# A change to a kernel

A Trainium2 kernel in raw Bass. Each change is traced through the code before it is run; then its result is given, and at the end why.

## The inputs

The reference program's inputs, by name, type and shape:

~~~text
x: float32 [4, 256, 256]
ctx_768: float32 [4, 4096, 192]
L0_xattn_Wq: float32 [256, 1024]
L0_xattn_Wk: float32 [192, 1024]
L0_xattn_Wv: float32 [192, 1024]
L0_xattn_Wo: float32 [1024, 256]
L0_xattn_bo: float32 [256]
L0_attn_q_w: float32 [256, 256]
L0_attn_k_w: float32 [256, 256]
L0_attn_v_w: float32 [256, 256]
L0_attn_Wq: float32 [16, 16, 16]
L0_attn_Wk: float32 [16, 16, 16]
L0_attn_g_w: float32 [256, 256]
L0_attn_g_b: float32 [256]
L0_attn_base_decay_logits: float32 [16, 16]
L0_attn_out_w: float32 [256, 256]
L0_attn_out_b: float32 [256]
L0_attn_ln_g: float32 [256]
L0_attn_ln_b: float32 [256]
L0_ffn_gate_w: float32 [8, 256]
L0_ffn_w1: float32 [8, 256, 256]
L0_ffn_b1: float32 [8, 256]
L0_ffn_w2: float32 [8, 256, 256]
L0_ffn_b2: float32 [8, 256]
L0_ffn_w3: float32 [8, 256, 256]
L0_ffn_b3: float32 [8, 256]
L0_ffn_sw1: float32 [512, 256]
L0_ffn_sw2: float32 [512, 256]
L0_ffn_sw3: float32 [256, 512]
~~~

## The kernel

This version passes the check below. Parts that the changes do not touch are left out, as marked.

~~~python
import concourse.bass as bass
from concourse import mybir
from contextlib import ExitStack
import math
F32 = mybir.dt.float32
F32R = mybir.dt.float32r
ALU = mybir.AluOpType
ACT = mybir.ActivationFunctionType
AX = mybir.AxisListType
P = 128
DM = 256
ROWS = 256
RT = ROWS // P
# ... lines 14 to 16 left out
DH = 64
CH = 512
# ... lines 19 to 23 left out
def cross_attention(nc, nb, top, d):
    ctx = ExitStack()
    with ctx:
        def sb(name, shape, dt=F32):
            return ctx.enter_context(nc.sbuf_tensor(name, shape, dt))
        def sem(name):
            return ctx.enter_context(nc.semaphore(name))
        x1, ident = top["x1"], top["ident"]
        NR = nb * RT
        PAIRS = nb * HEADS // 2
        C = sb("C", [P, 6, KEYS // 2], F32R)
        craw = sb("craw", [P, 3, CH])
        KH = sb("KH", [P, 2, NC, CH], F32R)
        KL = sb("KL", [P, 2, NC, CH], F32R)
        V = sb("V", [P, NC * KT, QH * DH])
        PR = sb("PR", [P, 3, 2, 2, ROWS])
        acc = sb("acc", [P, 2, 2, ROWS])
        accf = sb("accf", [P, 2, ROWS])
        wk = sb("wk", [P, 2, 6, P], F32R)
        wv = sb("wv", [P, 6, QH * DH], F32R)
# ... lines 44 to 47 left out
        amx = sb("amx", [P, 2, RT, NC])
        nmx = sb("nmx", [P, 2 * RT])
        diag = sb("diag", [P, 2 * RT, P], F32R)
# ... lines 51 to 54 left out
        zero = sb("zero", [P, 1])
        warm = sb("warm", [P, 1])
        xnT = sb("xnT_sb", [P, 2, ROWS])
        bo = acc[:, 0, 0, :]
        st6, mv, rs = sb("st6", [P, NR, 6]), sb("mv", [P, NR, 2]), sb("rs", [P, NR])
        half = lambda h: slice(h * DH, h * DH + DH)
        pr_flat = PR[:, :, :, :, :].rearrange("p a h k n -> p (a h k n)")
        nm_flat = NM[:, :, :].rearrange("p h n -> p (h n)")
        xin = PR[:, :, :, :, :].rearrange("p a h k n -> p (a h k) n")[:, 0:NR, :]
        raw = V[:, :, :].rearrange("p a n -> p (a n)")
        rawk, rawv = raw[:, 2048:4096], raw[:, 6144:8192]
        raw0k = nm_flat[:, 0:3 * P].rearrange("p (t m) -> p t m", t=3)
        raw0v = pr_flat[:, 2048:2048 + 3 * QH * DH].rearrange("p (t m) -> p t m", t=3)
        xnT_of = lambda b: (xnT[:, :, :] if b == 0 else pr_flat[:, 1536 + 512 * b:2048 + 512 * b].rearrange("p (t n) -> p t n", t=2)
                            if b < 3 else nm_flat.rearrange("p (t n) -> p t n", t=2))
        kh = KH[:, 1, :, :].rearrange("p (s c) n -> p s (c n)", s=2)
        kl = KL[:, 1, :, :].rearrange("p (s c) n -> p s (c n)", s=2)
        craw1 = raw[:, 4608:6144].rearrange("p (t n) -> p t n", t=3)
        ps = ctx.enter_context(nc.psum_tensor("ps1", [P, 8, 512], F32))
        psN, psQ, psL, psX, psB, psO = ps[:, 4, :], ps[:, 5, 0:ROWS], ps[:, 7, ROWS:2 * ROWS], ps[:, 6, :], ps[:, 6, :], ps[:, 7, 0:ROWS]
        psG = ps[:, 4:6, :]
        score_bank = lambda t, hf: 2 * ((t + hf) % 2)
        low_bank = lambda t: ps[:, 5 if t % NC == 0 else score_bank(t, 0), :]
# ... lines 78 to 83 stand in the diff
        craw_in = [sem(f"craw_in{i}") for i in range(2)]
        chi, cready = sem("chi"), sem("cready")
        wk_in = [sem(f"wk_in{i}") for i in range(2)]
        wq_in = [sem(f"wq_in{i}") for i in range(2)]
        wo_in = [sem(f"wo_in{i}") for i in range(2)]
        wv_in = sem("wv_in")
        k_ps, k_hi, k_lo = sem("k_ps"), sem("k_hi"), sem("k_lo")
        v_ps, v_sb = sem("v_ps"), sem("v_sb")
        g_ps, g_max = sem("g_ps"), sem("g_max")
        seeded, seeded_h1, s_ps, p_ready, pv_done = sem("seeded"), sem("seeded_h1"), sem("s_ps"), sem("p_ready"), sem("pv_done")
        acc_done, fold_done = sem("acc_done"), sem("fold_done")
        q_ps, q_hi, q_ready = sem("q_ps"), sem("q_hi"), sem("q_ready")
        m_ready, m_diag, nm_ps, nm_sb = sem("m_ready"), sem("m_diag"), sem("nm_ps"), sem("nm_sb")
        o_sb, l_ps, l_sb, rl_ready, ot_ready = sem("o_sb"), sem("l_ps"), sem("l_sb"), sem("rl_ready"), sem("ot_ready")
        out_ps, x_added = sem("out_ps"), sem("x_added")
        ln = norm_sems(sem, "n1")
# ... lines 100 to 110 left out
        FIRST_ROUNDS = {1: (None, 0), 2: (1, 2), 3: (3, None), 4: (None, 4), 5: (5, 6), 6: (7, 8), 7: (9, 10), 8: (11, 12), 9: (13, 14)}
        NORMED = [range(RT), range(RT, NR)]
        REFRESH = {1: 0, 3: 1, 5: 2, 7: 3}
        k_num = lambda it, job: 8 * it + 4 * job[1] + job[2]
        v_num = lambda it, job: 8 * it + job[1]
        def has_job(t, final):
            return not (final and t >= NEXT_QUAD)
        def loops(quad):
            for it in range(nb * NG):
                b, g = it // NG, it % NG
                quad(it, b, g, g == NG - 1 and b < nb - 1, it == nb * NG - 1)
        def wait_drained(eng, it, t, side):
            job = JOBS[t % PER]
            it = it - 1 if t < 0 else it
            if job[0] == "K":
# ... lines 126 to 139 stand in the diff
                    sp.dma_start(wk[half(h), slot, :, :].bitcast(F32).rearrange("p (s t) m -> p s t m", s=2), src).then_inc(wk_in[slot], 16)
            def load_wv(g):
                src = d["wv_split"][bass.ds(g, 1), :, 0:3, :].rearrange("o (s r) t m -> r (o s) t m", s=2)
                for h in range(2):
                    sp.dma_start(wv[half(h), :, :].bitcast(F32).rearrange("p (s t) m -> p s t m", s=2), src).then_inc(wv_in, 16)
            def load_wq(p, slot):
                sp.dma_start(wq[:, slot, :, :], d["wq"][bass.ds(p, 1)].rearrange("o p t m -> p (o t) m")).then_inc(wq_in[slot], 16)
            def load_wo(p, slot):
                for h in range(2):
                    sp.dma_start(wo[half(h), slot, :], d["wo"][bass.ds(p, 1), half(h), h, :].rearrange("o p m -> p (o m)")).then_inc(wo_in[slot], 16)
            def load_xnT(b):
                sp.dma_start(xnT[:], d["xnT"][bass.ds(b, 1)].rearrange("o p t n -> p (o t) n")).then_inc(xn_in, 16)
            def load_raw(src, columns, dst, landed):
                src = src.rearrange("p (t n) -> p t n", t=2)
                for h in range(2):
# ... lines 155 to 173 stand in the diff
            sp.wait_ge(wlo, 3)
            for s in range(2):
                for rows, src, dst in blocks:
# ... lines 177 to 197 stand in the diff
                of_next = lambda k: (g * 2 + k) % (HEADS // 2)
                def renew(j):
                    if j > 0:
                        sp.wait_ge(cready, b * 4 + 4 + j)
                    load_ctx(b + 1, j, craw, craw_in[0])
                if not final:
                    sp.wait_ge(k_ps, 8 * it + 4)
                    load_wk(of_next(2), 0)
                    sp.wait_ge(q_ps, 2 * it + 1)
                    load_wq(of_next(2), 0)
                if last:
                    renew(0)
                sp.wait_ge(out_ps, 2 * it + 1)
                load_wo(of_next(0), 0)
                if not final:
                    sp.wait_ge(q_ps, 2 * it + 2)
                    load_wq(of_next(3), 1)
# ... lines 215 to 217 left out
                if not final:
                    sp.wait_ge(k_ps, 8 * it + 8)
                    load_wk(of_next(3), 1)
# ... lines 221 to 228 left out
                load_wo(of_next(1), 1)
            loops(quad)
        @block.tensor
        def _(pe):
            def transpose_pair(r):
                if r >= 4:
                    pe.wait_ge(ln["t_sb"], r - 2)
                for k in range(2):
                    pe.wait_ge(ln["normed"], r + k + 1)
                    for t in range(2):
                        mm = pe.transpose(ps[:, row_bank(r), k * DM + t * P:k * DM + t * P + P], x1[:, RT + r + k, t * P:t * P + P], ident[:, :])
                    mm.then_inc(ln["t_ps"], 1)
            def project_q(slot):
                for t in range(2):
                    mm = pe.matmul(psQ, wq[:, slot, t, :], xnT[:, t, :], start=(t == 0), stop=(t == 1))
                mm.then_inc(q_ps, 1)
            PARTS = [(a, b, t) for a, b in ((0, 0), (0, 1), (1, 0)) for t in range(3)]
            def project_k(slot, j, low, high, middle, after):
                for i, (w, c, t) in enumerate(PARTS):
                    for h, out in enumerate((low, high)):
                        mm = pe.matmul(out, wk[half(h), slot, 3 * w + t, :], C[half(h), 3 * c + t, j * CH:j * CH + CH],
# ... lines 250 to 253 left out
            def project_v(v, low, high, middle, after):
                for k in range(2):
                    keys = slice((2 * v + k) * P, (2 * v + k) * P + P)
                    for i, (c, w, t) in enumerate(PARTS):
                        for h, out in enumerate((low, high)):
                            mm = pe.matmul(out[:, k * 256:k * 256 + 256], C[half(h), 3 * c + t, keys], wv[half(h), 3 * w + t, :],
# ... lines 260 to 269 left out
            def guess(pair, slot, n):
                c, t = CHUNK[n // 2], n % 2
                pe.wait_ge(k_hi, 2 * (4 * pair + job_of(c)) + side_of(c) + 1)
                for h in range(2):
                    mm = pe.matmul(ps[:, 4 + h, :], qh[half(h), slot, t * P:t * P + P], KH[half(h), slot, c, :], start=True, stop=True)
                mm.then_inc(g_ps, 1)
            def scores(slot, c, hf, first_bank):
                for k in range(2):
                    keys = slice((2 * hf + k) * P, (2 * hf + k) * P + P)
                    for keys_of, q in ((KH, qh), (KH, ql), (KL, qh)):
                        for h in range(2):
                            mm = pe.matmul(ps[:, first_bank + h, k * ROWS:k * ROWS + ROWS], keys_of[half(h), slot, c, keys],
                                           q[half(h), slot, :], start=False, stop=True, skip_group_check=True)
                mm.then_inc(s_ps, 1)
            def weighted_sum(pi, c, hf, slot, first, last):
                for k in range(2):
                    for h in range(2):
                        hd = 2 * pi + h
                        mm = pe.matmul(psO[half(h), :], V[:, c * KT + 2 * hf + k, hd * DH:hd * DH + DH], PR[:, slot, h, k, :],
# ... lines 289 to 292 left out
            def row_sums(start):
                for h in range(2):
                    mm = pe.matmul(psL[half(h), :], ones_r[:, 0:DH].bitcast(F32), accf[:, h, :], start=start, stop=True, skip_group_check=True)
                mm.then_inc(l_ps, 1)
            def project_out(slot):
                for t in range(RT):
                    mm = pe.matmul(psX[:, t * DM:t * DM + DM], Otn[:, t * P:t * P + P], wo[:, slot, :], start=True, stop=True)
                mm.then_inc(out_ps, 1)
            def first_guess(n):
                if n == 0:
                    pe.wait_ge(q_ready, 1)
                else:
                    pe.wait_ge(g_max, n)
                guess(0, 0, n)
            pe.wait_ge(c_in, 80)
            transpose_pair(0)
            for i, job in enumerate(FIRST_JOBS):
                before, mid = FIRST_ROUNDS.get(i, (None, None))
                if i == 1:
                    pe.wait_ge(ln["t_sb"], RT)
# ... lines 313 to 322 stand in the diff
                    pe.wait_ge(k_lo if done[0] == "K" else v_sb, 2 * (4 * done[1] + done[2] if done[0] == "K" else done[1]) + 2)
                if before is not None:
                    first_guess(before)
                if i == 0:
                    pe.wait_ge(wlo, 1)
                if job[0] == "K" and job[1] == 0:
                    pe.wait_ge(cready, job[2] + 1)
                if job == ("K", 1, 0):
                    pe.wait_ge(wk_in[1], 32)
                project(job, ps[:, 2 * (i % 2), :], ps[:, 6 if i % 2 == 0 else 3, :],
                        (lambda: first_guess(mid)) if mid is not None else (lambda: None))
            first_guess(15)
            pe.wait_ge(filled, 2)
            pe.wait_ge(ln["t_sb"], NR)
# ... lines 337 to 342 left out
            def quad(it, b, g, last, final):
                for t in range(PER):
# ... lines 345 to 382 left out
                    if has_job(t, final):
# ... lines 384 to 390 left out
                        if last and job[0] == "K" and job[1] == 2:
                            pe.wait_ge(cready, b * 4 + 4 + job[2] + 1)
# ... lines 393 to 420 left out
            pe.wait_ge(wo_in[0], (nb * NG + 1) * 32)
# ... lines 422 to 426 left out
            pe.wait_ge(wo_in[1], (nb * NG + 1) * 32)
# ... lines 428 to 431 left out
        def _(act):
            def root(k):
                tiles = rs[:, NORMED[k].start:NORMED[k].stop]
                act.wait_ge(ln["var"], k + 1)
                act.activation(tiles, tiles, ACT.Sqrt).then_inc(ln["sqrt"], 1)
            def copy_pair(r):
                for k in range(2):
                    act.wait_ge(ln["t_ps"], r + 2)
                    act.activation(xnT_of(r // RT)[:, :, k * P:k * P + P], ps[:, row_bank(r), k * DM:k * DM + DM].rearrange("p (t n) -> p t n", t=2),
                                   ACT.Copy).then_inc(ln["t_sb"], 1)
            def values(v, banks):
                act.wait_ge(v_ps, v + 1)
                for side in range(2):
                    k = 16 * side + 2 * v
                    act.activation(V[:, k:k + 2, :].rearrange("p a n -> p (a n)"), banks[side], ACT.Copy).then_inc(v_sb, 1)
            def context_hi(j, src):
                act.activation(C[:, 0:3, j * CH:j * CH + CH], src, ACT.Copy).then_inc(chi, 1)
            def keys_hi(slot, j, side, bank):
                act.activation(KH[:, slot, j + 4 * side, :], bank, ACT.Copy).then_inc(k_hi, 1)
            def max_diagonals():
                for i in range(2 * RT):
                    ins = act.activation(diag[:, i, :], ident[:, :], ACT.Copy, scale=nmx[:, i:i + 1])
                ins.then_inc(m_diag, 1)
# ... lines 455 to 469 stand in the diff
                    if job == ("K", 1, 0):
                        act.wait_ge(wk_st, 96)
                    act.wait_ge(k_ps, 4 * job[1] + job[2] + 1)
                    for side in range(2):
                        keys_hi(job[1], job[2], side, banks[side])
                else:
                    if job[1] == 1:
# ... lines 477 to 500 stand in the diff
            act.wait_ge(v_sb, 8)
            act.wait_ge(xst, 16 * nb)
            def quad(it, b, g, last, final):
                for t in range(PER):
                    pi, s = t // NC, t % NC
                    p, T = it * 2 + pi, it * PER + t
                    nslot = 1 - pi
                    more = not (final and pi == 1)
                    job = JOBS[t] if has_job(t, final) else None
                    banks = [score_bank(t, hf) for hf in range(2)]
                    def weights(t, hf):
                        T, bank = it * PER + t, score_bank(t, hf)
                        act.wait_ge(s_ps, 2 * T + hf + 1)
                        act.wait_ge(pv_done, T + hf + 1)
# ... lines 515 to 517 left out
                    if t == 0:
                        act.activation(warm[:], zero[:], ACT.Exp)
# ... lines 520 to 531 left out
                    if s < NC - 1:
                        act.wait_ge(nm_sb, p + 1)
                        act.wait_ge(p_ready, 2 * T + 2)
                        if s == 0:
                            act.activation(ps[:, banks[1], :].rearrange("p (k n) -> p k n", k=2),
                                           NM[:, 0:1, :].to_broadcast([P, 2, ROWS]), ACT.Copy).then_inc(seeded, 1)
# ... lines 538 to 549 left out
                    if last and t in REFRESH:
                        j = REFRESH[t]
                        act.wait_ge(craw_in[0], 192 + (b * 4 + j + 1) * 64)
# ... lines 553 to 555 left out
                        context_hi(j, craw[:, :, :])
            loops(quad)
        @block.vector
        def _(dve):
            def context_lo(j, src):
                k = slice(j * CH, j * CH + CH)
                dve.tensor_tensor(C[:, 3:6, k], src, C[:, 0:3, k].bitcast(F32), ALU.subtract).then_inc(cready, 1)
            def keys_lo(slot, j, side, bank):
                c = j + 4 * side
                dve.tensor_tensor(KL[:, slot, c, :], bank, KH[:, slot, c, :].bitcast(F32), ALU.subtract).then_inc(k_lo, 1)
# ... lines 566 to 584 left out
            def split_q(slot, pair):
                dve.wait_ge(q_ps, pair + 1)
                dve.tensor_scalar(qh[:, slot, :], psQ, float(DH) ** -0.5, None, ALU.mult).then_inc(q_hi, 1)
                dve.wait_ge(q_hi, pair + 1)
                dve.scalar_tensor_tensor(out=ql[:, slot, :], in0=psQ, scalar=float(DH) ** -0.5, in1=qh[:, slot, :].bitcast(F32),
                                         op0=ALU.mult, op1=ALU.subtract).then_inc(q_ready, 1)
# ... lines 591 to 597 left out
                dve.reciprocal(Otn[:, :], Otn[:, :]).then_inc(rl_ready, 1)
            def divide(pair):
                dve.wait_ge(rl_ready, pair + 1)
                dve.wait_ge(o_sb, pair + 1)
                dve.tensor_tensor(Otn[:, :], Ou[:, :], Otn[:, :], ALU.mult).then_inc(ot_ready, 1)
            def add_rows(slot, pair):
                dve.wait_ge(out_ps, pair + 1)
                dve.wait_ge(x_added, pair + 1)
                rows = x1[:, bass.ds(slot * RT, RT), :].rearrange("p o n -> p (o n)")
                dve.tensor_tensor(rows, psX, rows, ALU.add).then_inc(x_added, 1)
            def stats(k):
                for r in NORMED[k]:
                    dve.bn_stats(st6[:, r, :], xin[:, r, :]).then_inc(ln["stats"], 1)
                for r in NORMED[k]:
                    dve.wait_ge(ln["stats"], r + 1)
# ... lines 613 to 637 stand in the diff
                        chunk_max(0, n)
                if job == ("K", 1, 0):
                    dve.wait_ge(wv_st, 96)
                if job[0] == "K":
# ... lines 642 to 648 stand in the diff
            negate_max(0)
            dve.wait_ge(filled, 4)
            dve.wait_ge(init, 1)
            dve.wait_ge(wlo, 4)
            dve.wait_ge(v_sb, 8)
            dve.wait_ge(xst, 16 * nb)
            dve.sem_inc(x_added, 1)
            def quad(it, b, g, last, final):
                for t in range(PER):
                    pi, s = t // NC, t % NC
                    p, T = it * 2 + pi, it * PER + t
                    more = not (final and pi == 1)
                    if s == 0:
                        dve.wait_ge(pv_done, T + 2)
                        dve.wait_ge(ot_ready, p + 1)
# ... lines 664 to 688 left out
                        chunk_max(p + 1, ROUNDS[s][3])
                    if last and t - 1 in REFRESH:
                        j = REFRESH[t - 1]
                        dve.wait_ge(chi, b * 4 + 4 + j + 1)
                        context_lo(j, craw[:, :, :])
            loops(quad)
            dve.wait_ge(pv_done, PAIRS * NC + 2)
            dve.wait_ge(ot_ready, PAIRS + 1)
            copy_o()
            add_rows(nb, PAIRS)
            copy_l(PAIRS)
            invert_l(PAIRS)
            divide(PAIRS)
            add_rows(nb, PAIRS + 1)
# ... lines 703 to 715 stand in the diff
                pool.wait_ge(cready, j)
                pool.tensor_tensor(C[:, 3:6, k], src, C[:, 0:3, k].bitcast(F32), ALU.subtract).then_inc(cready, 1)
            context_lo(1, craw1)
            context_lo(2, craw[:, :, :])
# ... lines 720 to 725 stand in the diff
            pool.tensor_tensor(x1[:, RT:, :], xin, bo.unsqueeze(1).to_broadcast([P, NR, DM]), ALU.add).then_inc(init, 1)
            pool.wait_ge(init, 1)
            pool.sem_inc(acc_done, 2)
            pool.sem_inc(fold_done, 1)
            def quad(it, b, g, last, final):
                for t in range(PER):
                    pi, s = t // NC, t % NC
                    p, T = it * 2 + pi, it * PER + t
                    flat = lambda a: a.rearrange("p h k n -> p (h k n)")
                    for hf in range(2):
                        pool.wait_ge(p_ready, 2 * T + hf + 1)
                        if s == 0 and hf == 0:
                            pool.wait_ge(fold_done, p + 1)
                            pool.tensor_tensor(flat(acc[:, :, :, :]), flat(PR[:, pr_slot(t, hf), :, :, :]),
                                               zero[:, 0:1].to_broadcast([P, 4 * ROWS]), ALU.add).then_inc(acc_done, 1)
# ... lines 741 to 748 left out
def norm_sems(sem, name):
    return {k: sem(f"{name}_{k}") for k in ("stats", "mean", "var", "sqrt", "rstd", "normed", "t_ps", "t_sb")}
def tail(nc, nb, top, d, out):
    ctx = ExitStack()
    with ctx:
        def sb(name, shape, dt=F32):
            return ctx.enter_context(nc.sbuf_tensor(name, shape, dt))
        def sem(name):
            return ctx.enter_context(nc.semaphore(name))
        x1, ident = top["x1"], top["ident"]
        NR, W, HR, E = nb * RT, 512, 4, 8
        NX = 2 * E
        u = sb("u", [P, NR, DM])
        seq, sely, dl, dec, gb = sb("seq", [P, W]), sb("sely", [P, 4, 32]), sb("dl", [P, 2]), sb("dec", [P, 2]), sb("gb", [P, 2])
        gw, iota, sw12, sw3 = sb("gw", [P, 2, E]), sb("iota", [P, E]), sb("sw12", [P, 2, 2, W]), sb("sw3", [P, 4, DM])
        be = sb("be", [P, E, 3, 2])
# ... lines 765 to 773 left out
        norm_tiles = lambda x: (sb("st6" + x, [P, NR, 6]), sb("mv" + x, [P, NR, 2]), sb("rs" + x, [P, NR]))
        st_a, st_b, st_c = norm_tiles("a"), norm_tiles("b"), norm_tiles("c")
        def room(*tensors):
            with ExitStack() as part:
                return [part.enter_context(nc.sbuf_tensor(*t)) for t in tensors]
# ... lines 779 to 793 left out
        ps = ctx.enter_context(nc.psum_tensor("ps2", [P, 8, 512], F32))
        w_in, r_in, sel_in, ow_in = sem("w_in"), sem("r_in"), sem("sel_in"), sem("ow_in")
        sw_in, g_in, s3_in, be_in = sem("sw_in"), sem("g_in"), sem("s3_in"), sem("be_in")
        we_in, wl_in, bc_in = [sem(f"we_in{i}") for i in range(3)], [sem(f"wl_in{i}") for i in range(3)], [sem(f"bc_in{i}") for i in range(2)]
        na, nc4 = norm_sems(sem, "na"), norm_sems(sem, "nc")
        nbb = {k: sem(f"nb_{k}") for k in ("stats", "mean", "var", "sqrt", "rstd")}
        pr_ps, ropes, r_ps, qr_ready, gate_ready, kk_ready = (sem(x) for x in ("pr_ps", "ropes", "r_ps", "qr_ready", "gate_ready", "kk_ready"))
        vhi, vlo, dec_ready, dect_ready, sel_ready = (sem(x) for x in ("vhi", "vlo", "dec_ready", "dect_ready", "sel_ready"))
        vb_ps, kv_ready, m_done, qm_ready, y_ps, y_sb = (sem(x) for x in ("vb_ps", "kv_ready", "m_done", "qm_ready", "y_ps", "y_sb"))
        o_ps, h_added, scaled, ub, lnb, x_done = sem("o_ps"), sem("h_added"), sem("scaled"), sem("ub"), sem("lnb"), sem("x_done")
        lg_ps, chain, ex, wm_ready, wm_ps, wm_sb, wm_out = (sem(x) for x in ("lg_ps", "chain", "ex", "wm_ready", "wm_ps", "wm_sb", "wm_out"))
        z_ps, z_silu, z_ready, zo_ps, zo_added = sem("z_ps"), sem("z_silu"), sem("z_ready"), sem("zo_ps"), sem("zo_added")
        h_ps, t1_ready, h_ready, x3_ps, t3_ready, t3m_ready, x2_ps, xy_ready, y_ready = (sem("e_" + x) for x in (
            "h_ps", "t1_ready", "h_ready", "x3_ps", "t3_ready", "t3m_ready", "x2_ps", "xy_ready", "y_ready"))
        wt_hi, wt_lo, hh_ready, hl_ready, w_hi, w_lo = (sem(x) for x in ("wt_hi", "wt_lo", "hh_ready", "hl_ready", "w_hi", "w_lo"))
        y_zero, f_ps, f_ready, stored = sem("y_zero"), sem("f_ps"), sem("f_ready"), sem("stored")
# ... lines 810 to 812 left out
        x_pair = lambda hf, i: x1[:, RT + HR * hf + 2 * i:RT + HR * hf + 2 * i + 2, :].rearrange("p r n -> p (r n)")
# ... lines 814 to 833 left out
        block = ctx.enter_context(nc.Block())
        @block.sync
        def _(sp):
# ... lines 837 to 851 left out
            def load_expert(X, landed):
                sp.dma_start(raw(X), d["we"][expert_of(X)].rearrange("p a t n -> p (a t) n")).then_inc(landed, 16)
# ... lines 854 to 870 left out
            for X in range(E):
                if X == 6:
                    sp.wait_ge(x_done, NR)
# ... lines 874 to 897 left out
        def _(pe):
            def transposes(s, hf, src, bank):
                for r in rows(hf):
                    pe.wait_ge(s["normed"], r + 1)
                    for t in range(2):
                        mm = pe.transpose(ps[:, bank(r), (r % 2) * DM + t * P:(r % 2) * DM + t * P + P], src[:, r, t * P:t * P + P], ident[:, :])
# ... lines 904 to 963 left out
            def logits(hf):
                pe.wait_ge(nc4["t_sb"], HR * hf + HR)
# ... lines 966 to 970 left out
            def routes(hf):
                pe.wait_ge(wm_ready, hf + 1)
                for r in range(HR):
                    mm = pe.transpose(ps[0:2 * E, 3, r * P:r * P + P], wm[:, r, :], ident[:, :])
# ... lines 975 to 993 left out
            def product(X, a, m, src, src_split, bank):
                if X < E:
                    passes = [(raw(X), src, t) for t in range(2)]
# ... lines 997 to 1033 left out
            def rows_of_y(hf, i):
# ... lines 1035 to 1038 left out
                for r in range(2):
                    for t in range(2):
                        mm = pe.transpose(ps[:, bank, r * DM + t * P:r * DM + t * P + P], yacc[hf][:, t, (2 * i + r) * P:(2 * i + r) * P + P], ident[:, :])
                mm.then_inc(f_ps, 1)
            transposes(na, 0, u, lambda r: 6 + r % HR // 2)
            pe.wait_ge(na["t_sb"], HR)
# ... lines 1045 to 1054 left out
            for n in range(3):
                for s in range(STEPS):
                    step(STEPS * n + s)
                    if n == 1 and s == 0:
                        pe.wait_ge(na["t_sb"], 2 * HR)
# ... lines 1060 to 1143 left out
        def _(act):
            def root(s, hf, rs):
                act.wait_ge(s["var"], hf + 1)
                act.activation(rs[:, HR * hf:HR * hf + HR], rs[:, HR * hf:HR * hf + HR], ACT.Sqrt).then_inc(s["sqrt"], 1)
            def columns(s, hf, bank, dst):
                for r in rows(hf):
                    act.wait_ge(s["t_ps"], r - r % 2 + 2)
                    act.activation(dst[:, :, r % HR * P:r % HR * P + P],
                                   ps[:, bank(r), (r % 2) * DM:(r % 2) * DM + DM].rearrange("p (t n) -> p t n", t=2), ACT.Copy).then_inc(s["t_sb"], 1)
# ... lines 1153 to 1158 left out
            def values_hi(n):
# ... lines 1160 to 1162 left out
                act.activation(vh[:, n % 2, :], ps[:, 7, :], ACT.Copy).then_inc(vhi, 1)
            def queries(n):
# ... lines 1165 to 1167 left out
                act.activation(qr[:, n % 2, :], ps[:, 4, :], ACT.Copy).then_inc(qr_ready, 1)
            def copy_y(n):
                act.wait_ge(y_ps, 4 * n + 4)
                act.activation(yT[:, n // 2, n % 2, :], ps[:, 2, :], ACT.Copy).then_inc(y_sb, 1)
# ... lines 1172 to 1174 left out
            def copy_routes(hf):
                act.wait_ge(wm_ps, hf + 1)
                act.activation(wmT[:, hf, :], ps[0:2 * E, 3, :], ACT.Copy).then_inc(wm_sb, 1)
# ... lines 1178 to 1183 left out
            def hidden(X):
# ... lines 1185 to 1187 left out
                if X >= E:
                    for m in range(2):
# ... lines 1190 to 1192 left out
                        act.activation(hTs[:, 0, m, :], hT[:, X % 2, m, :], ACT.Copy).then_inc(hh_ready, 1)
            def weights_hi(X):
# ... lines 1195 to 1197 left out
                act.activation(hi_of(X), raw(X), ACT.Copy).then_inc(w_hi, 1)
            root(na, 0, st_a[2])
# ... lines 1200 to 1206 left out
            act.activation(selvr[:, :, :], selv, ACT.Copy).then_inc(sel_ready, 1)
# ... lines 1208 to 1210 left out
            root(na, 1, st_a[2])
# ... lines 1212 to 1218 left out
            root(nbb, 0, st_b[2])
            queries(3)
            root(nc4, 0, st_c[2])
# ... lines 1222 to 1235 left out
            root(nbb, 1, st_b[2])
            weights_hi(8)
            hidden(6)
            root(nc4, 1, st_c[2])
            columns(nc4, 1, lambda r: wt_bank(1, r), wT[1])
            act.wait_ge(nc4["t_sb"], 2 * HR)
            act.activation(wTs[:, 0, :, :], wT[1][:, :, :], ACT.Copy).then_inc(wt_hi, 1)
# ... lines 1243 to 1257 left out
        def _(dve):
            def norm_stats(s, hf, src, tiles):
                st6, mv, rs = tiles
                for r in rows(hf):
                    dve.bn_stats(st6[:, r, :], src(r)).then_inc(s["stats"], 1)
                for r in rows(hf):
                    dve.wait_ge(s["stats"], r + 1)
                    dve.bn_aggr(mv[:, r, :], st6[:, r, :]).then_inc(s["mean"], 1)
                dve.wait_ge(s["mean"], HR * hf + HR)
                dve.tensor_scalar(rs[:, HR * hf:HR * hf + HR], mv[:, HR * hf:HR * hf + HR, 1], EPS, None, ALU.add).then_inc(s["var"], 1)
            def norm_root(s, hf, tiles):
                rs = tiles[2][:, HR * hf:HR * hf + HR]
                dve.wait_ge(s["sqrt"], hf + 1)
                dve.reciprocal(rs, rs).then_inc(s["rstd"], 1)
                dve.wait_ge(s["rstd"], hf + 1)
            def norm_apply(s, hf, src, tiles):
                norm_root(s, hf, tiles)
                for r in rows(hf):
                    dve.tensor_scalar(u[:, r, :], src(r), tiles[1][:, r, 0:1], tiles[2][:, r:r + 1], ALU.subtract, ALU.mult).then_inc(s["normed"], 1)
            row = lambda r: x1[:, RT + r, :]
            def rotate(n, i):
# ... lines 1279 to 1281 left out
                dve.tensor_tensor(t1[:, i, :], ps[:, 4 + i, :], rope[:, 0, :], ALU.mult).then_inc(ropes, 1)
                dve.tensor_tensor(t2[:, i, :], ps[:, 4 + i, :], rope[:, 1, :], ALU.mult).then_inc(ropes, 1)
            def values_lo(n):
                dve.wait_ge(vhi, n + 1)
                dve.tensor_tensor(vl[:, n % 2, :], ps[:, 7, :], vh[:, n % 2, :].bitcast(F32), ALU.subtract).then_inc(vlo, 1)
            def keys(n):
# ... lines 1288 to 1291 left out
                dve.scalar_tensor_tensor(out=kk[:, n % 2, :], in0=ps[:, 5, :], scalar=0.25, in1=gate[:, :],
                                         op0=ALU.mult, op1=ALU.mult).then_inc(kk_ready, 1)
            def step(J):
# ... lines 1295 to 1299 left out
                dve.tensor_tensor(ps[:, J % 2, :], ps[:, J % 2, :], kk[:, g, :], ALU.mult).then_inc(kv_ready, 1)
# ... lines 1301 to 1303 left out
                dve.tensor_tensor_scan(M[:, J % 2, :], dect[:, g, :], ps[:, J % 2, :], 0.0, ALU.mult, ALU.add).then_inc(m_done, 1)
# ... lines 1305 to 1309 left out
            def scale_rows(hf):
                norm_root(nbb, hf, st_b)
                for r in rows(hf):
                    dve.scalar_tensor_tensor(out=u[:, r, :], in0=u[:, r, :], scalar=st_b[1][:, r, 0:1], in1=vecs[:, 1, :],
                                             op0=ALU.subtract, op1=ALU.mult).then_inc(scaled, 1)
            def add_rows(hf):
                dve.wait_ge(lnb, HR * hf + HR)
                for r in rows(hf):
                    dve.wait_ge(scaled, r + 1)
                    dve.scalar_tensor_tensor(out=row(r), in0=u[:, r, :], scalar=st_b[2][:, r:r + 1], in1=row(r),
                                             op0=ALU.mult, op1=ALU.add).then_inc(x_done, 1)
# ... lines 1321 to 1326 left out
            def below_max(hf):
# ... lines 1328 to 1330 left out
                link(dve.tensor_tensor(lg[:, :, :], scores, by_row(mx), ALU.subtract))
            def best_two(hf):
# ... lines 1333 to 1335 left out
                link(dve.tensor_tensor(lg[:, :, :], lg[:, :, :], by_row(sm), ALU.mult))
# ... lines 1337 to 1340 left out
                for k in range(2):
                    link(dve.tensor_reduce(mx[:, :], score[:, :, :], AX.X, ALU.max))
                    link(dve.tensor_tensor(hot[:, :, :], score[:, :, :], by_row(mx), ALU.is_ge))
                    link(dve.scalar_tensor_tensor(out=cand[:, :, :], in0=hot[:, :, :], scalar=-float(E), in1=order, op0=ALU.mult, op1=ALU.add))
# ... lines 1345 to 1347 left out
                    if k == 0:
                        link(dve.scalar_tensor_tensor(out=sc2[:, :, :], in0=one, scalar=-4.0, in1=lg[:, :, :], op0=ALU.mult, op1=ALU.add))
                        score = sc2
                link(dve.tensor_tensor(wm[:, :, E:2 * E], wm[:, :, E:2 * E], hot[:, :, :], ALU.add))
                dve.tensor_tensor(wm[:, :, 0:E], wm[:, :, E:2 * E], lg[:, :, :], ALU.mult).then_inc(wm_ready, 1)
            def shared_product(hf, m):
# ... lines 1354 to 1358 left out
                dve.tensor_tensor(zT[:, m, :], ps[:, z_bank(hf, 2 * m + 1), :], zs[:, n % 2, :], ALU.mult).then_inc(z_ready, 1)
# ... lines 1360 to 1362 left out
            def weigh_first(X):
# ... lines 1364 to 1368 left out
                for m in range(2):
                    dve.wait_ge(h_ps, 2 * X + m + 1)
                    dve.tensor_tensor(hT[:, X % 2, m, :], ps[:, op_bank(op_index[1, X], m), :], bc[:, X % 2, 0, :], ALU.mult).then_inc(t1_ready, 1)
            def weigh_third(X):
                for m in range(2):
                    dve.wait_ge(x3_ps, 2 * X + m + 1)
                    bank = ps[:, op_bank(op_index[3, X], m), :]
                    dve.tensor_tensor(bank, bank, bc[:, X % 2, 0, :], ALU.mult).then_inc(t3_ready, 1)
            def mask_third(X):
                if X >= 2:
                    dve.wait_ge(y_ready, 2 * (X - 2) + 2)
                for m in range(2):
                    dve.wait_ge(t3_ready, 2 * X + m + 1)
                    dve.scalar_tensor_tensor(out=t3[:, X % 2, m, :], in0=ps[:, op_bank(op_index[3, X], m), :], scalar=be[:, expert_of(X), 2, m:m + 1],
                                             in1=bc[:, X % 2, 1, :], op0=ALU.add, op1=ALU.mult).then_inc(t3m_ready, 1)
            def second_by_third(X):
                for m in range(2):
                    dve.wait_ge(x2_ps, 2 * X + m + 1)
                    dve.wait_ge(t3m_ready, 2 * X + m + 1)
                    dve.scalar_tensor_tensor(out=t3[:, X % 2, m, :], in0=ps[:, op_bank(op_index[2, X], m), :], scalar=be[:, expert_of(X), 1, m:m + 1],
                                             in1=t3[:, X % 2, m, :], op0=ALU.add, op1=ALU.mult).then_inc(xy_ready, 1)
            def weights_lo(X):
                dve.wait_ge(w_hi, X - E + 1)
                dve.tensor_tensor(lo_of(X), raw(X), hi_of(X).bitcast(F32), ALU.subtract).then_inc(w_lo, 1)
# ... lines 1393 to 1400 left out
            for g in range(2):
                dve.tensor_scalar(dect[:, g, :], seq[:, :], dec[:, g:g + 1], None, ALU.mult).then_inc(dect_ready, 1)
# ... lines 1403 to 1478 left out
            dve.tensor_tensor(wTs[:, 1, :, :], wT[1][:, :, :], wTs[:, 0, :, :].bitcast(F32), ALU.subtract).then_inc(wt_lo, 1)
# ... lines 1480 to 1508 left out
        def _(pool):
            def step(J):
# ... lines 1511 to 1516 left out
                pool.tensor_tensor(qm[:, J % 8, :], M[:, J % 2, :], qr[:, n % 2, :], ALU.mult).then_inc(qm_ready, 1)
            def biases(i):
# ... lines 1519 to 1522 left out
                else:
                    pool.tensor_tensor(x1[:, RT + r, :], x1[:, RT + r, :], vecs[:, 2, :], ALU.add).then_inc(lnb, 1)
# ... lines 1525 to 1533 left out
            def hidden_lo(X):
                for m in range(2):
                    pool.wait_ge(hh_ready, 2 * (X - E) + m + 1)
                    pool.tensor_tensor(hTs[:, 1, m, :], hT[:, X % 2, m, :], hTs[:, 0, m, :].bitcast(F32), ALU.subtract).then_inc(hl_ready, 1)
# ... lines 1538 to 1548 left out
            for X in range(4, E):
                add_to_y(X)
                if X == 5:
                    pool.wait_ge(x_done, NR)
# ... lines 1553 to 1558 left out
def build(nc, nb, d, x1_out):
    top_ctx = ExitStack()
    with top_ctx:
        def sb(name, shape, dt=F32):
            return top_ctx.enter_context(nc.sbuf_tensor(name, shape, dt))
        x1 = sb("x1", [P, (nb + 1) * RT, DM])
        top = dict(x1=x1, ident=sb("ident_sb", [P, P]))
        cross_attention(nc, nb, top, d)
        tail(nc, nb, top, d, x1_out)
NB = 4
SCRATCH = {"xnT": (NB, P, 2, ROWS), "wk_split": (HEADS // 2, P, 4, P), "wv_split": (NG, P, 4, QH * DH), "wm_rows": (16, NB * ROWS)}
def layout(I, nb):
# ... lines 1571 to 1574 left out
    x, ctx = I["x"][:nb], I["ctx_768"][:nb]
    A["x"] = x.reshape(nb * RT, P, DM).transpose(1, 0, 2)
    t = ctx.transpose(0, 2, 1)
    c = np.stack([t[:, :P], np.concatenate([t[:, P:], t[:, P:]], 1)], 2)
    A["ctx"] = c.reshape(nb, P, 2, NC, CH).transpose(0, 3, 1, 2, 4)
    rows = lambda W: np.stack([W[:P], np.concatenate([W[P:], W[P:]], 0)], 1)
    A["wk"] = rows(I["L0_xattn_Wk"]).reshape(P, 2048)
    A["wv"] = rows(I["L0_xattn_Wv"]).reshape(P, 2048)
    A["wq"] = I["L0_xattn_Wq"].reshape(2, P, HEADS // 2, P).transpose(2, 1, 0, 3)
    wo = I["L0_xattn_Wo"].reshape(HEADS // 2, 2, 1, DH, DM)
    A["wo"] = rep(wo, (HEADS // 2, 2, 2, DH, DM)).reshape(HEADS // 2, 2, P, DM).transpose(0, 2, 1, 3)
    A["bo"] = rep(I["L0_xattn_bo"], (P, DM))
    A["ident"] = np.eye(P, dtype=np.float32)
# ... lines 1588 to 1619 left out
def kernel(**inputs):
# ... lines 1621 to 1627 left out
    out = nc.dram_tensor("out_0", (P, NB * RT, DM), F32, kind="ExternalOutput").ap()
# ... lines 1629 to 1631 left out
~~~

## The check

Each version is built for the chip and then run in the instruction-level simulator with its race detector on. The run must end, and the outputs must be finite and agree with the reference within bounds. A version can fail by a data race, a semaphore race, a deadlock, NaN or inf, wrong values, a read of memory that it has not written, or a refusal by the build. The simulator fills memory that was never written with NaN and refuses most reads of bytes that still belong to an earlier tile.

## Change 1, to the kernel above

~~~diff
--- before.py
+++ after.py
@@ -78,6 +78,7 @@
         pr_slot = lambda t, hf: 2 if hf else t % 2
         row_bank = lambda r: [1, 7][r // 2 % 2]
         x_in, xs_in, c_in, w0v_in = sem("x_in"), sem("xs_in"), sem("c_in"), sem("w0v_in")
+        zeroed = sem("zeroed")
         wkraw_in, wvraw_in, wk_st, wv_st = sem("wkraw_in"), sem("wvraw_in"), sem("wk_st"), sem("wv_st")
         whi, wlo, xst, xn_in = sem("whi"), sem("wlo"), sem("xst"), sem("xn_in")
         init, filled = sem("init"), sem("filled")
@@ -126,14 +127,17 @@
                 eng.wait_ge(k_lo, 2 * k_num(it, job) + side + 1)
             else:
                 eng.wait_ge(v_sb, 2 * v_num(it, job) + side + 1)
+        def context_parts(b, j, h, dst):
+            src = d["ctx"][bass.ds(b, 1), j + 4 * h]
+            return [(dst[half(h), 0:2, :], src[:, 0:DH, :, :].rearrange("o p t n -> p (o t) n")),
+                    (dst[half(h), 2:3, :], src[:, DH:P, 0:1, :].rearrange("o p t n -> p (o t) n"))]
         block = ctx.enter_context(nc.Block())
         @block.sync
         def _(sp):
             def load_ctx(b, j, dst, landed):
                 for h in range(2):
-                    src = d["ctx"][bass.ds(b, 1), j + 4 * h]
-                    sp.dma_start(dst[half(h), 0:2, :], src[:, 0:DH, :, :].rearrange("o p t n -> p (o t) n")).then_inc(landed, 16)
-                    sp.dma_start(dst[half(h), 2:3, :], src[:, DH:P, 0:1, :].rearrange("o p t n -> p (o t) n")).then_inc(landed, 16)
+                    for to, src in context_parts(b, j, h, dst):
+                        sp.dma_start(to, src).then_inc(landed, 16)
             def load_wk(p, slot):
                 src = d["wk_split"][bass.ds(p, 1), :, 0:3, :].rearrange("o (s r) t m -> r (o s) t m", s=2)
                 for h in range(2):
@@ -155,19 +159,18 @@
                     sp.dma_start(dst[half(h), 0:2, :], src[0:DH, :, 0:columns]).then_inc(landed, 16)
                     sp.dma_start(dst[half(h), 2:3, :], src[DH:P, 0:1, 0:columns]).then_inc(landed, 16)
             sp.dma_start(xin[:, 0:RT, :], d["x"][:, 0:RT, :]).then_inc(x_in, 16)
-            sp.dma_start(ident[:], d["ident"]).then_inc(c_in, 16)
             load_raw(d["wk"], P, raw0k, c_in)
-            load_ctx(0, 0, craw, craw_in[0])
             load_wq(0, 0)
-            sp.dma_start(xin[:, RT:NR, :], d["x"][:, RT:NR, :]).then_inc(xs_in, 16)
             load_raw(d["wv"], QH * DH, raw0v, w0v_in)
             load_ctx(0, 1, craw1, craw_in[1])
-            sp.dma_start(rawk, d["wk"]).then_inc(wkraw_in, 16)
             sp.wait_ge(cready, 1)
             load_ctx(0, 2, craw, craw_in[0])
+            sp.dma_start(rawk, d["wk"]).then_inc(wkraw_in, 16)
             sp.dma_start(rawv, d["wv"]).then_inc(wvraw_in, 16)
+            load_wq(1, 1)
             sp.dma_start(bo, d["bo"]).then_inc(xst, 16)
-            load_wq(1, 1)
+            sp.wait_ge(cready, 3)
+            load_ctx(0, 3, craw, craw_in[0])
             blocks = [(slice(0, DH), slice(0, 2), slice(0, 2)), (slice(DH, P), slice(0, 1), slice(2, 3))]
             wks = kh.bitcast(F32).rearrange("p s (t h m) -> p s t h m", t=2, h=HEADS // 2)
             wvs = kl.bitcast(F32).rearrange("p s (t g m) -> p s t g m", t=2, g=NG)
@@ -177,21 +180,19 @@
                     for i in range(dst.stop - dst.start):
                         sp.dma_start(d["wk_split"][:, s * DH:s * DH + DH, dst.start + i, :].rearrange("h p m -> p h m"),
                                      wks[rows, s, src.start + i, :, :]).then_inc(wk_st, 16)
-            sp.wait_ge(ln["t_sb"], NR)
-            for b in range(1, nb):
-                sp.dma_start(d["xnT"][b], xnT_of(b)).then_inc(xst, 16)
-            sp.wait_ge(cready, 3)
-            load_ctx(0, 3, craw, craw_in[0])
-            load_wo(0, 0)
-            load_wo(1, 1)
-            sp.wait_ge(wk_st, 96)
-            load_wk(1, 1)
             sp.wait_ge(wlo, 4)
             for s in range(2):
                 for rows, src, dst in blocks:
                     for i in range(dst.stop - dst.start):
                         sp.dma_start(d["wv_split"][:, s * DH:s * DH + DH, dst.start + i, :].rearrange("g p m -> p g m"),
                                      wvs[rows, s, src.start + i, :, :]).then_inc(wv_st, 16)
+            sp.wait_ge(wk_st, 96)
+            load_wk(1, 1)
+            load_wo(0, 0)
+            load_wo(1, 1)
+            sp.wait_ge(ln["t_sb"], NR)
+            for b in range(1, nb):
+                sp.dma_start(d["xnT"][b], xnT_of(b)).then_inc(xst, 16)
             sp.wait_ge(wv_st, 96)
             sp.wait_ge(xst, 16 * nb)
             def quad(it, b, g, last, final):
@@ -313,10 +314,10 @@
                     pe.wait_ge(wq_in[0], 16)
                     project_q(0)
                     pe.wait_ge(wlo, 2)
-                if i == 2:
+                if i == 5:
                     transpose_pair(2)
                     transpose_pair(4)
-                if i == 4:
+                if i == 6:
                     transpose_pair(6)
                 if i >= 2:
                     done = FIRST_JOBS[i - 2]
@@ -455,15 +456,23 @@
             def seed(first_bank, row):
                 act.activation(ps[:, first_bank:first_bank + 2, :].rearrange("p h (k n) -> p h k n", k=2),
                                row.unsqueeze(2).to_broadcast([P, 2, 2, ROWS]), ACT.Copy).then_inc(seeded, 1)
+            act.dma_start(ident[:], d["ident"]).then_inc(c_in, 16)
+            for h in range(2):
+                for to, src in context_parts(0, 0, h, craw):
+                    act.dma_start(to, src).then_inc(craw_in[0], 16)
+            act.wait_ge(zeroed, 1)
+            act.activation(warm[:], zero[:], ACT.Sqrt)
+            root(0)
             act.wait_ge(c_in, 80)
             act.activation(wk[:, 0, 0:3, :], raw0k, ACT.Copy).then_inc(whi, 1)
-            root(0)
             act.wait_ge(craw_in[0], 64)
             context_hi(0, craw[:, :, :])
             copy_pair(0)
             act.wait_ge(w0v_in, 64)
             act.activation(wv[:, 0:3, :], raw0v, ACT.Copy).then_inc(whi, 1)
             root(1)
+            act.wait_ge(craw_in[1], 64)
+            context_hi(1, craw1)
             for i, job in enumerate(FIRST_JOBS):
                 banks = [ps[:, 2 * (i % 2), :], ps[:, 6 if i % 2 == 0 else 3, :]]
                 if job[0] == "K":
@@ -477,24 +486,21 @@
                         act.wait_ge(cready, 2)
                     values(job[1], banks)
                 if i == 0:
-                    act.wait_ge(craw_in[1], 64)
-                    context_hi(1, craw1)
+                    act.wait_ge(craw_in[0], 128)
+                    context_hi(2, craw[:, :, :])
                     act.wait_ge(wkraw_in, 16)
                     act.activation(kh[:, 0, :], rawk, ACT.Copy).then_inc(whi, 1)
                 if i == 1:
-                    act.wait_ge(craw_in[0], 128)
-                    context_hi(2, craw[:, :, :])
+                    act.wait_ge(wvraw_in, 16)
+                    act.activation(kl[:, 0, :], rawv, ACT.Copy).then_inc(whi, 1)
+                if i == 4:
+                    act.wait_ge(craw_in[0], 192)
+                    context_hi(3, craw[:, :, :])
                     act.wait_ge(wlo, 2)
                     copy_pair(2)
                     copy_pair(4)
-                if i == 2:
-                    act.wait_ge(wvraw_in, 16)
-                    act.activation(kl[:, 0, :], rawv, ACT.Copy).then_inc(whi, 1)
-                if i == 3:
+                if i == 5:
                     copy_pair(6)
-                if i == 4:
-                    act.wait_ge(craw_in[0], 192)
-                    context_hi(3, craw[:, :, :])
             act.wait_ge(m_ready, 1)
             max_diagonals()
             act.wait_ge(k_lo, 12)
@@ -613,25 +619,25 @@
                     dve.bn_aggr(mv[:, r, :], st6[:, r, :]).then_inc(ln["mean"], 1)
                 dve.wait_ge(ln["mean"], NORMED[k].stop)
                 dve.tensor_scalar(rs[:, NORMED[k].start:NORMED[k].stop], mv[:, NORMED[k].start:NORMED[k].stop, 1], EPS, None, ALU.add).then_inc(ln["var"], 1)
-            def normed(k):
+            def inverse_root(k):
                 tiles = rs[:, NORMED[k].start:NORMED[k].stop]
                 dve.wait_ge(ln["sqrt"], k + 1)
                 dve.reciprocal(tiles, tiles).then_inc(ln["rstd"], 1)
-                dve.wait_ge(ln["rstd"], k + 1)
-                for r in NORMED[k]:
-                    dve.tensor_scalar(x1[:, RT + r, :], xin[:, r, :], mv[:, r, 0:1], rs[:, r:r + 1], ALU.subtract, ALU.mult).then_inc(ln["normed"], 1)
             dve.wait_ge(x_in, 16)
             stats(0)
+            inverse_root(0)
+            dve.wait_ge(ln["rstd"], 1)
+            for r in NORMED[0]:
+                dve.tensor_scalar(x1[:, RT + r, :], xin[:, r, :], mv[:, r, 0:1], rs[:, r:r + 1], ALU.subtract, ALU.mult).then_inc(ln["normed"], 1)
             dve.wait_ge(whi, 1)
             dve.tensor_tensor(wk[:, 0, 3:6, :], raw0k, wk[:, 0, 0:3, :].bitcast(F32), ALU.subtract).then_inc(wlo, 1)
-            normed(0)
             dve.wait_ge(chi, 1)
             context_lo(0, craw[:, :, :])
             dve.wait_ge(xs_in, 16)
             stats(1)
             dve.wait_ge(whi, 2)
             dve.tensor_tensor(wv[:, 3:6, :], raw0v, wv[:, 0:3, :].bitcast(F32), ALU.subtract).then_inc(wlo, 1)
-            normed(1)
+            inverse_root(1)
             for i, job in enumerate(FIRST_JOBS):
                 for n in FIRST_ROUNDS.get(i, ()):
                     if n is not None:
@@ -642,7 +648,7 @@
                     drain(0, job, [ps[:, 2 * (i % 2), :], ps[:, 6 if i % 2 == 0 else 3, :]])
                 if i == 0:
                     split_q(0, 0)
-                if i == 1:
+                if i == 2:
                     dve.wait_ge(whi, 3)
                     dve.tensor_tensor(kh[:, 1, :], rawk, kh[:, 0, :].bitcast(F32), ALU.subtract).then_inc(wlo, 1)
             chunk_max(0, 15)
@@ -703,13 +709,15 @@
             dve.wait_ge(x_added, PAIRS + 3)
         @block.gpsimd
         def _(pool):
-            pool.memset(zero[:], 0.0)
+            pool.memset(zero[:], 0.0).then_inc(zeroed, 1)
             pool.memset(accf[:, :, :], 1.0)
             pool.memset(Otn[:, :], 0.0).then_inc(ot_ready, 1)
             pool.memset(x1[:, 0:RT, :], 0.0).then_inc(filled, 1)
             pool.memset(ones_r[:, :].bitcast(F32), 1.0).then_inc(filled, 1)
             pool.wait_ge(filled, 2)
             pool.sem_inc(filled, 2)
+            pool.wait_ge(x_in, 16)
+            pool.dma_start(xin[:, RT:NR, :], d["x"][:, RT:NR, :]).then_inc(xs_in, 16)
             def context_lo(j, src):
                 k = slice(j * CH, j * CH + CH)
                 pool.wait_ge(chi, j + 1)
@@ -720,6 +728,9 @@
             pool.wait_ge(whi, 4)
             pool.wait_ge(wlo, 3)
             pool.tensor_tensor(kl[:, 1, :], rawv, kl[:, 0, :].bitcast(F32), ALU.subtract).then_inc(wlo, 1)
+            pool.wait_ge(ln["rstd"], 2)
+            for r in NORMED[1]:
+                pool.tensor_scalar(x1[:, RT + r, :], xin[:, r, :], mv[:, r, 0:1], rs[:, r:r + 1], ALU.subtract, ALU.mult).then_inc(ln["normed"], 1)
             context_lo(3, craw[:, :, :])
             pool.wait_ge(ln["t_ps"], NR)
             pool.wait_ge(xst, 16 * nb)
~~~

### Trace

1. Hunks in order.
 - Declarations: new semaphore `zeroed`.
 - `context_parts(b, j, h, dst)` is lifted out of `load_ctx`, with the same slices.
 - SP preamble: `ident`, context chunk 0 and the second part of `x` leave SP. The `rawk` load moves behind `cready` 1. `load_ctx(0, 3)` moves ahead of the weight stores. The `wv_split` stores precede `load_wk(1, 1)`, and the xnT stores come last.
 - PE: `transpose_pair(2)` and `(4)` go from i 2 to 5, `(6)` from 4 to 6.
 - ACT: it issues `ident` and chunk 0, warms Sqrt, and runs `root(0)` earlier. Chunk 1 hi precedes the loop, chunk 2 goes to i 0, `kl` hi to i 1, pairs 2 and 4 to i 4, pair 6 to i 5.
 - DVE: tiles 0 and 1 are normalised earlier, `inverse_root(1)` no longer normalises, and `kh` lo moves to i 2.
 - Pool: it increments `zeroed`, issues the second `x` load, and normalises tiles 2 to 7.

2. Do the DMA totals still match? `c_in`: ident gives 16 and `load_raw(d["wk"]...)` gives 4×16, so 80, as ACT and PE wait. `craw_in[0]`: ACT issues 4 DMAs, 64. SP adds the next 64 only after `sp.wait_ge(cready, 1)`, and `cready` 1 follows `chi` 1, which follows ACT's `wait_ge(craw_in[0], 64)`. The third 64 follows `cready` 3, which needs `chi` 3, issued after ACT's wait for 128. Every wait takes a full total, so increments from two queues never substitute for each other. The Trainium skill's page on DMA bandwidth and descriptors says only the full count means landed data, and these waits respect that.

3. Is `craw` overwritten while still read? Chunk 0 readers are ACT (`chi` 1) and DVE (`cready` 1); chunk 2 is issued after `cready` 1. Chunk 2 readers are ACT (`chi` 3) and Pool (`cready` 3); chunk 3 is issued after `cready` 3. Neither reload overtakes a reader.

4. Start-up, for a cycle. Pool memsets `zero`, so `zeroed` = 1, and ACT's warm read has initialised bytes. DVE `stats(0)` needs `x_in` only and gives `var` 1; ACT `root(0)` gives `sqrt` 1; DVE gives `rstd` 1 and `normed` 1, 2. ACT then takes `c_in` 80, giving `whi` 1, and DVE gives `wlo` 1. ACT `context_hi(0)` gives `chi` 1 and DVE `cready` 1. PE transposes pair 0, and ACT copies it at `t_ps` 2. Pool passes `x_in` and issues the second `x`; DVE sees `xs_in` 16 and gives `var` 2. ACT has issued `whi` 2 and runs `root(1)`; DVE gives `wlo` 2 and `rstd` 2. ACT's `craw_in[1]` wait depends on DMAs issued before any SP wait. The chain runs through.

5. The new Pool reads: `xin`, `mv`, `rs` behind `pool.wait_ge(ln["rstd"], 2)`. `rs` is final at that reciprocal. `mv` was complete for DVE through `dve.wait_ge(ln["mean"], NORMED[k].stop)`, ahead of `rstd` 2. The DMA into `xin[:, RT:NR]` is covered because DVE waited `xs_in` 16 first. All operands are SBUF, with two fp32 `[P, 1]` scalars, so the ban on GpSimd touching PSUM is not met. Each core uses its own partitions, and the producer is waited on.

6. Can `normed` be met by the wrong increments? DVE gives 1 and 2, Pool 3 to 8. PE's pair 0 waits for `normed` 2, ACT's `copy_pair(0)` follows, then `whi` 2, then DVE's wait for it, then `rstd` 2, then Pool. DVE's two are therefore always first, and Pool adds in row order.

7. Now the loop, with the moved waits.
 - i=0: PE needs `wlo` 1 and, for a first K job, `cready` 1. ACT drains, waits `craw_in[0]` 128, makes `chi` 3, then `whi` 3. Pool context 1 and 2 lead to `cready` 3, with no PE dependence beyond job 0.
 - i=1: ACT gives `whi` 4 after `wvraw_in`, whose load SP issues after `cready` 1 only.
 - i=2: DVE takes its guesses 1 and 2, and gives `wlo` 3. PE's guesses there need `g_max` 1 and 2, which DVE supplies in turn.
 - Pool then passes `whi` 4 and `wlo` 3, gives `wlo` 4, and `normed` 3 to 8, before `context_lo(3)`.

8. Does PE at i=5 close a cycle with Pool or ACT? PE needs `normed` 3 to 6, dependent on nothing later than DVE i=2. `transpose_pair(4)` needs `t_sb` 2, given by pair 0. ACT at i=4 has drained job 4, takes chunk 3 (`craw_in[0]` 192, after `cready` 3), then waits `t_ps` 4 and 6, which PE gives at the start of i=5. At i=6 PE waits `t_sb` 4, which `copy_pair(2)` gives, and produces `t_ps` 8 for ACT's `copy_pair(6)` after job 5. No cycle.

9. When is `("K", 0, 3)` run? FIRST_JOBS is in a left-out part. `context_hi(3)` stood at i=4 before as well, so a job needing `cready` 4 must be at 5 or later. At i=5, PE meets Pool's normed rows first, then, there or later, `cready` 4, which Pool gives after `chi` 4 from ACT at i=4, ahead of ACT's `t_ps` waits. That order holds.

10. PSUM at the moved places: pairs use banks 1 and 7, projections 0, 2, 6 and 3, guesses 4 and 5. Bank 7 is rewritten by pair 6 after `t_sb` 4, when both pair 2 copies are complete; bank 1 by pair 4 after `t_sb` 2. ACT reads pair 2 from bank 7 while PE writes bank 1, so no shared bank.

11. SBUF aliases. `copy_pair(2)` and `(4)` write `pr_flat` 2048 to 3072, over `raw0v` at 2048 to 2816; `act.wait_ge(wlo, 2)` closes DVE's read. `copy_pair(6)` writes NM over `raw0k`, finished at `wlo` 1. `xin` is `pr_flat` 0 to 2048, untouched. `craw1` is overwritten by values of V job 1 onward, after `act.wait_ge(cready, 2)`. `rawk` and `rawv` occupy V columns 2048 to 4096 and 6144 to 8192; V jobs 0 to 3 write 0 to 2048 and 4096 to 6144. In the quads DVE first waits `xst` 64, and those stores are issued by SP after `wlo` 4, so both raw reads are complete.

12. SP order: `cready` 3, `wlo` 3, six stores (96), `wlo` 4, six stores (96), `wk_st` 96, `load_wk(1, 1)`. Could PE's `wk_in[1]` 32 wait at K 1 0 hang? The chain needs `wlo` 4, available after DVE i=2, whereas the earlier order waited for `t_sb` 8, whose last copy stood at ACT i=3 with transposes at PE i=4. K 1 0 therefore comes no earlier than i=4, and the new chain is ready. KH slot 1 is reused after `wk_st` 96 and KL slot 1 after `wv_st` 96. The xnT stores then wait `t_sb` 8; `xst` totals 16+48 = 64.

13. Pool's `init` overwrites the normalised `x1` after `t_ps` 8, so PE has read them. `bo` and the xnT stores are covered by `xst` 64. `warm` is rewritten only by ACT.

14. Nothing found breaks an order or a count. The riskiest new access is Pool's normalisation of `xin[:, r, :]` with DVE's statistics, closed by `pool.wait_ge(ln["rstd"], 2)`; the riskiest timing is PE's i=5 wait on it, closed by Pool doing it before `context_lo(3)`. The forecast is a pass, with residual doubt on the hidden job list.

Verdict before the run: it passes the check (chance of passing: 86 in 100).

### Result

The version passed the check. It also gave the right result on a Trainium2 chip.

## Why change 1 passed

A near version failed with a semaphore race:

~~~text
SemaphoreRace: Pool (I-27367) waits for semaphore $102 c_in >= 16, which can be met by Activation (I-20437) (incremented it to 16) and also by SP (I-55) (incremented it to 64): on hardware the wait may pass after either.
~~~

From that version to this one:

~~~diff
--- before.py
+++ after.py
@@ -717,5 +717,5 @@
             pool.wait_ge(filled, 2)
             pool.sem_inc(filled, 2)
-            pool.wait_ge(c_in, 16)
+            pool.wait_ge(x_in, 16)
             pool.dma_start(xin[:, RT:NR, :], d["x"][:, RT:NR, :]).then_inc(xs_in, 16)
             def context_lo(j, src):
~~~

The change lets two queues raise one semaphore. `c_in` now gets 16 from ACT's `ident` load and 4×16 = 64 from SP's `load_raw(d["wk"], P, raw0k, c_in)`. ACT and PE wait for all 80, so both producers must have finished.

The easiest place to break this is Pool's wait before its new load of `xin[:, RT:NR, :]`. Here it is `pool.wait_ge(x_in, 16)`, and in the printed code one DMA raises `x_in`, SP's load of `xin[:, 0:RT, :]`. Only that completion can meet it.

The near version differs in this line alone and waits for `c_in` 16. Its message says Activation (incremented to 16) or SP (incremented to 64) can meet that wait. The rule, that a wait must not be meetable by either of two increments that nothing orders, comes from the message and the check. The Trainium skill's DMA page adds that an intermediate semaphore value does not tell which bytes have landed.

The later consumers hold too. DVE waits for `xs_in` 16 before `stats(1)`. Pool normalises tiles 2 to 7 after `ln["rstd"]` 2 and before `context_lo(3, craw[:, :, :])`. PE takes those rows only at i 5 and 6. `craw_in[0]` also has two queues, but SP adds the semaphore's second 64 only after `cready` 1, which follows ACT's wait for 64.

The trace in hindsight. Step 2 decided it: "Every wait takes a full total, so increments from two queues never substitute for each other". This covers `c_in` 80 and `craw_in[0]` 64, 128 and 192, and the near version's wait for 16 does not keep to it. Step 4 follows Pool's `x_in` wait, though the trace never counts its single producer. Steps 5 to 9 close the moved normalisation and the later transposes.

Steps 9 and 12 placed jobs of the left-out FIRST_JOBS by inference from the earlier order. The pass settles the doubt about that list for the simulator, and the separate chip run gave the right result.

To carry over. When DMAs that raise one semaphore are split over the SP and ACT queues, as here, check that each wait on it takes the total of both, or that the later increment is ordered after the earlier wait or after the increments that wait counted; for any other partial wait, look for a semaphore with one producer.
